# A change to a kernel

A Trainium2 kernel in raw Bass. Each change is traced through the code before it is run; then its result is given, and at the end why.

## The inputs

From the reference program:

~~~python
kernel_name = 'mk_adaln_d2_jaxref_r8_fe24c0'
~~~

The reference program's inputs, by name, type and shape:

~~~text
L0_attn_x: float32 [4, 1024, 128]
L0_attn_W_attn: float32 [128, 384]
L0_attn_b_attn: float32 [384]
L0_attn_W_proj: float32 [128, 128]
L0_attn_b_proj: float32 [128]
L0_ffn_gate_w: float32 [8, 128]
L0_ffn_experts_gate_up: float32 [8, 352, 128]
L0_ffn_experts_down: float32 [8, 128, 176]
L0_ffn_shared_gate_w: float32 [352, 128]
L0_ffn_shared_up_w: float32 [352, 128]
L0_ffn_shared_down_w: float32 [128, 352]
L0_ffn_shared_expert_gate_w: float32 [1, 128]
L0_c: float32 [4, 128]
L0_wmod: float32 [128, 768]
L1_attn_in_W: float32 [128, 128]
L1_attn_in_b: float32 [128]
L1_attn_log_dt: float32 [128]
L1_attn_C: float32 [128, 32, 2]
L1_attn_log_A_real: float32 [128, 32]
L1_attn_A_imag: float32 [128, 32]
L1_attn_D_skip: float32 [128]
L1_attn_glu_W: float32 [256, 128]
L1_attn_glu_b: float32 [256]
L1_attn_out_W: float32 [128, 128]
L1_attn_out_b: float32 [128]
L1_ffn_Wg: float32 [8, 128]
L1_ffn_W1: float32 [8, 352, 128]
L1_ffn_W2: float32 [8, 352, 128]
L1_ffn_W3: float32 [8, 128, 352]
L1_c: float32 [4, 128]
L1_wmod: float32 [128, 768]
~~~

## The kernel

This version passes the check below. Parts that the changes do not touch are left out, as marked.

~~~python
from contextlib import ExitStack
import numpy as np
import concourse.bass as bass
from concourse import mybir
F32 = mybir.dt.float32
BF16 = mybir.dt.bfloat16
U32 = mybir.dt.uint32
ALU = mybir.AluOpType
ACT = mybir.ActivationFunctionType
AX = mybir.AxisListType
P = 128
NB, T, C = 4, 1024, 128
TOK = NB * T
NT = TOK // P
TPB = T // P
ST = 512
NH, HD = 16, 8
# ... lines 18 to 36 left out
def after(eng, sem, n):
    if not (isinstance(n, int) and n <= 0):
        eng.wait_ge(sem, n)
def staged(eng, count, *stages, unroll=2):
    deep = max(delay for delay, f in stages)
# ... lines 42 to 48 left out
class Work:
    pass
# ... lines 51 to 69 left out
def front_phase(nc, w, d, m):
    with ExitStack() as ctx:
        sb = lambda n, s, t=F32: ctx.enter_context(nc.sbuf_tensor(n, s, t))
        ps = lambda n, s, t=F32: ctx.enter_context(nc.psum_tensor(n, s, t))
# ... lines 74 to 90 left out
        pT, pq = ps("pT", [P, ST]), ps("pq", [P, 4, ST])
# ... lines 92 to 108 left out
        with nc.Block() as block:
            @block.sync
            def _(sp):
# ... lines 112 to 115 left out
                def rope_part(u):
                    sp.dma_start(w.rope[:, :, u * ST:(u + 1) * ST], d.rope[:, :, u * ST:(u + 1) * ST]).then_inc(rope_in[u], 16)
# ... lines 118 to 180 left out
            def _(dve):
# ... lines 182 to 184 left out
                def statistics(b):
                    dve.wait_ge(x_in[b], 16)
                    batch_statistics(nc, link, w, b).then_inc(var_done, 1)
                def shifts(b):
                    dve.wait_ge(root_done, b + 1)
                    t = tiles_of(b)
                    link(v.reciprocal(w.rstd[:, t], w.t1[:, t]))
                    v.scalar_tensor_tensor(out=shift[:, t], in0=w.mean[:, t], scalar=-1.0, in1=w.rstd[:, t], op0=ALU.mult,
                                           op1=ALU.mult).then_inc(shifted, 1)
# ... lines 194 to 216 left out
                def turned(s):
# ... lines 218 to 222 left out
                    for n in range(4):
                        dve.wait_ge(qk_ps, 4 * s + n + 1)
                        v.scalar_tensor_tensor(out=raw[u][:, n, :], in0=pq[:, n, :], scalar=w.bqk[:, n:n + 1],
                                               in1=w.rope[:, n // 2, u * ST:(u + 1) * ST], op0=ALU.add, op1=ALU.mult).then_inc(qk_out, 1)
# ... lines 227 to 282 left out
            def _(act):
                def root(b):
                    act.wait_ge(var_done, b + 1)
                    of_batch = w.t1[:, b * TPB:(b + 1) * TPB]
                    nc.scalar.activation(of_batch, of_batch, ACT.Sqrt).then_inc(root_done, 1)
                def norm(s):
                    act.wait_ge(shifted, s // 2 + 1)
                    after(act, tr_done, s - 1)
                    for j in range(4):
                        t = 4 * s + j
                        ins = nc.scalar.activation(xn[s % 2][:, j, :], w.x[:, t, :], ACT.Identity, bias=shift[:, t:t + 1],
                                                   scale=w.rstd[:, t:t + 1])
                    ins.then_inc(norm_done, 1)
                def modulate(s):
# ... lines 297 to 300 left out
                    nc.scalar.activation(hT[s % 2][:], pT[:], ACT.Identity, bias=w.mod[:, 0, s // 2:s // 2 + 1],
                                         scale=w.mod[:, 1, s // 2:s // 2 + 1]).then_inc(h_done, 1)
# ... lines 303 to 359 left out
                def transpose(s):
                    pe.wait_ge(norm_done, s + 1)
                    after(pe, h_done, s)
                    for j in range(4):
                        ins = nc.tensor.transpose(pT[:, j * C:(j + 1) * C], xn[s % 2][:, j, :], w.ident[:])
                    ins.then_inc(tr_done, 1)
# ... lines 366 to 485 left out
def behind(t, m):
# ... lines 487 to 506 left out
def load_quad(sp, w, d, t):
    b, quad, buf = t // NQ, t % NQ, w.qk[t % 4]
    row = 0
    for n, rows in enumerate((3, 2, 1)):
        for side, term, step in ((0, n, 0), (1, 0, C * T)):
            for s in range(2):
# ... lines 513 to 515 left out
                sp.dma_start(buf[lo:lo + rows * HD, side].rearrange("p x t -> p (x t)"), src).then_inc(w.qk_in[t % 4], 16)
        row += rows
def attention_phase(nc, w, d):
    with ExitStack() as ctx:
        sb = lambda n, s, t=F32: ctx.enter_context(nc.sbuf_tensor(n, s, t))
        ps = lambda n, s, t=F32: ctx.enter_context(nc.psum_tensor(n, s, t))
# ... lines 522 to 539 left out
        places = w.powr[:].rearrange("p a g l -> p (a g l)")
# ... lines 541 to 565 left out
        with nc.Block() as block:
# ... lines 567 to 720 left out
            def _(act):
# ... lines 722 to 726 left out
                for t in range(NQUAD):
                    for m, units in enumerate(TITEMS):
# ... lines 729 to 735 left out
                        nc.scalar.activation(prob[:, at:at + len(units), 0:n], slot_of(t, m)[:, :, 0:n], ACT.Exp,
                                             scale=float(HD) ** -0.5).then_inc(exp_done, 1)
# ... lines 738 to 743 left out
            def _(dve):
# ... lines 745 to 797 left out
                for t in range(NQUAD + 1):
                    for m in range(NTI):
                        ring(behind(t, m))
NE = 8
SI = 352
# ... lines 803 to 811 stand in the diff
GU = 2 * P + 112
def chunks_of(width):
    return {176: [128, 48], 352: [128, 128, 96]}[width]
def weights_parts(nc, w, d, layer, ctx, banks_of, freed):
# ... lines 816 to 827 stand in the diff
    ahead = 1 - layer
    place = lambda e: 0 if e == NE else e + ahead
    def load(sp, e):
        if e == NE:
            u, srcs, dn_src = WB, (d.sg, d.su), d.sd
        else:
            u, srcs, dn_src = e % WB, [a[e] for a in ups], down[e]
            if e >= WB:
                sp.wait_ge(w_tr, place(e - WB) + 1)
        if layer == 0 and e < NE:
            sp.wait_ge(zeroed, 1)
            sp.dma_start(rows[u][:, 0:2], srcs[0].rearrange("(k r) c -> r k c", k=2)[0:P]).then_inc(w_in[u], 16)
            sp.dma_start(rows[u][0:48, 2], srcs[0][I + P:2 * I]).then_inc(w_in[u], 16)
            sp.dma_start(rows[u][64:112, 2], srcs[0][P:I]).then_inc(w_in[u], 16)
        else:
            for k, src in enumerate(srcs):
                sp.dma_start(rows[u][:, k], src.rearrange("(n p) c -> p n c", p=R)).then_inc(w_in[u], 16)
        sp.dma_start(dn[u][:, 0:dn_src.shape[1]], dn_src).then_inc(w_in[u], 16)
    def transposes(pe, e):
        u, nk, width = (WB, 2, SI) if e == NE else (e % WB, NK, I)
        pe.wait_ge(w_in[u], 16 * (4 if layer == 0 and e < NE else nk + 1) * (1 if e == NE else e // WB + 1))
        freed(pe, e, w_out)
        up, bank = banks_of(e)
# ... lines 851 to 862 left out
    def copies(act, e):
        nk, width = (2, SI) if e == NE else (NK, I)
        act.wait_ge(w_tr, place(e) + 1)
        if layer == 0 and e < NE:
            act.wait_ge(down_zeroed, 1)
        up, bank = banks_of(e)
# ... lines 869 to 883 left out
def route_parts(nc, w, d, layer, ctx, bank, gate):
# ... lines 885 to 896 left out
    sb = lambda n, s, t=F32: ctx.enter_context(nc.sbuf_tensor(f"{n}_{layer}", s, t))
# ... lines 898 to 902 left out
    ex = sb("ex", [P, NT, 8])
    den = sb("den", [P, NT])
    idx = sb("idx", [P, NT, 8], U32)
    idf = sb("idf", [P, NT, 2])
# ... lines 907 to 914 left out
    shift = sb("shift", [P, NT]) if layer == 1 else None
# ... lines 916 to 918 left out
    ge, jump = sb("ge", [P, MOST, NE]), sb("jump", [P, MOST, NE])
# ... lines 920 to 926 stand in the diff
    lg_ps, lg_out, sub_done, ex_done = sem("lg_ps"), sem("lg_out"), sem("sub_done"), sem("ex_done")
    counted, rank_in, ranked, slots_done = sem("counted"), sem("rank_in"), sem("ranked"), sem("slots_done")
    tails_set, tails_out, done_set = sem("tails_set"), sem("tails_out"), sem("done_set")
    g_ps, s_done, hid_done, d_ps, sh_out = sem("g_ps"), sem("s_done"), sem("hid_done"), sem("d_ps"), sem("sh_out")
# ... lines 931 to 936 stand in the diff
        pg, pd = bank[:, 2:6].rearrange("p (u k) t -> p u k t", k=2), bank[:, 6:8]
# ... lines 938 to 963 left out
    load_weights, transpose_weights, copy_weights, clear_rows, w_read, w_copied = weights_parts(nc, w, d, layer, ctx, banks_of, weights_freed)
# ... lines 965 to 978 left out
    def tail(sp, e):
        if e == 0:
            sp.wait_ge(tails_set, 1)
        at = sp.value_load(w.tail[0:1, e:e + 1], min_val=0, max_val=XROWS - P)
        sp.dma_start(d.xg[layer][bass.ds(at, P), :], w.empty[:, e]).then_inc(tails_out, 16)
    def gpsimd_part(pool):
        if layer == 0:
            clear_rows(pool)
        for k in range(2):
            nc.gpsimd.iota(w.h[k][:, :, C:C + 1].bitcast(U32), pattern=[[2, NT], [0, 1]], base=k,
                           channel_multiplier=2 * NT).then_inc(ids_set, 1)
        pool.wait_ge(ids_set, 2)
    def scatter(pool, n):
        t, k = divmod(n, 2)
        b = t // TPB
        if n % (2 * TPB) == 0:
            pool.wait_ge(h_kept, b + 1)
            pool.wait_ge(slots_done, b + 1)
        nc.gpsimd.indirect_dma_start(out=d.xg[layer], out_offset=bass.IndirectOffsetOnAxis(ap=w.slot[:, k, t:t + 1], axis=0),
                                     in_=w.h[k][:, t, :], in_offset=None).then_inc(scattered[b], 16)
    link = Chain(nc.vector, r_step)
    def tables(dve, wave):
# ... lines 1001 to 1005 left out
        if last:
            link(v.tensor_tensor(off[:], got, first_row[:], ALU.add))
            v.tensor_copy(w.tail[:], off[:]).then_inc(tails_set, 1)
# ... lines 1009 to 1038 left out
        v.tensor_copy(w.tile_expert[:, begin // UN:end // UN], word[:, 0:n // UN]).then_inc(tables_set, 1)
# ... lines 1040 to 1044 left out
        yield
    def vector_part(dve):
        v = nc.vector
        weight = lambda k, b: w.h[k][:, tiles_of(b), C + 1:C + 2].rearrange("p t o -> p (t o)")
        def statistics(b):
            if layer == 1:
                dve.wait_ge(gate.x_done, 2 * b + 2)
            batch_statistics(nc, link, w, b).then_inc(var_done, 1)
        def shifts(b):
            dve.wait_ge(root_done, b + 1)
            t = tiles_of(b)
# ... lines 1056 to 1063 stand in the diff
                v.tensor_tensor(h, h, w.modr[:, 2 * layer, b:b + 1, :].to_broadcast([P, 4, C]), ALU.add).then_inc(h_done, 1)
        def rows(b):
            dve.wait_ge(root_done, b + 1)
            link(v.reciprocal(w.rstd[:, tiles_of(b)], w.t1[:, tiles_of(b)]))
            for u in range(2):
                t0 = b * TPB + 4 * u
                for t in range(t0, t0 + 4):
                    ins = v.tensor_scalar(w.h[0][:, t, 0:C], w.x[:, t, :], w.mean[:, t:t + 1], w.rstd[:, t:t + 1],
                                          ALU.subtract, ALU.mult)
                link(ins)
# ... lines 1074 to 1080 stand in the diff
            dve.wait_ge(lg_out, b + 1)
            for t in range(b * TPB, (b + 1) * TPB):
                ins = v.max(top[:, t, :], lg[:, t, 0:NE])
# ... lines 1084 to 1089 stand in the diff
            link(v.tensor_copy(idf[:, s, :], idx[:, s, 0:2]))
            eb = w.iota[:, 0:NE].rearrange("p (e o) -> p e o", o=1).to_broadcast([P, NE, TPB])
            for k in range(2):
                of_k = idf[:, s, k:k + 1].rearrange("p t o -> p o t").to_broadcast([P, NE, TPB])
                ins = v.tensor_tensor(hot[:, k], eb, of_k, ALU.is_equal)
            link(ins)
            link(v.tensor_tensor(run[b][:, :, 1:TPB + 1], hot[:, 0], hot[:, 1], ALU.add))
            v.tensor_tensor_scan(out=cum[b][:].rearrange("p e t -> p (e t)"), data0=keep_sum[:].rearrange("p e t -> p (e t)"),
                                 data1=run[b][:].rearrange("p e t -> p (e t)"), initial=0.0, op0=ALU.mult,
                                 op1=ALU.add).then_inc(counted, 1)
# ... lines 1100 to 1105 stand in the diff
                dve.wait_ge(ex_done, 2 * b + 2)
                link(v.tensor_scalar(w.shw[:, s], w.shw[:, s], 1.0, None, ALU.add))
                v.reciprocal(w.shw[:, s], w.shw[:, s])
                link(v.tensor_reduce(den[:, s], ex[:, s, :], AX.X, ALU.add))
                link(v.reciprocal(weight(0, b), den[:, s]))
                v.tensor_tensor(weight(1, b), weight(0, b), ex[:, s, 1], ALU.mult)
            else:
                for k in range(2):
                    v.tensor_copy(weight(k, b), top[:, s, k])
            dve.wait_ge(rank_in, b + 1)
            ins = v.tensor_tensor(row[:], rank_ps.rearrange("p (e t) -> p e t", e=NE),
                                  first_row[:].rearrange("p (e o) -> p e o", o=1).to_broadcast([P, NE, TPB]), ALU.add)
            if b in wave_of:
                ins = v.tensor_copy(count[:, wave_of[b]], total_ps)
            ins.then_inc(ranked, 1)
            dve.wait_ge(ranked, b + 1)
            for k in range(2):
                ins = v.tensor_tensor(row_of[:, k], hot[:, k], row[:], ALU.mult)
            link(ins)
            link(v.tensor_reduce(slf[:], row_of[:].rearrange("p k e t -> p k t e"), AX.X, ALU.add))
            v.tensor_copy(w.slot[:, :, s], slf[:]).then_inc(slots_done, 1)
            dve.wait_ge(slots_done, b + 1)
# ... lines 1128 to 1148 left out
        else:
# ... lines 1150 to 1154 left out
            statistics(0)
            gate.gated(dve, 3)
            shifts(0)
            gate.residual(dve, 2)
            normed_rows(0)
            gate.gated(dve, 4)
            gate.residual(dve, 3)
            experts_of(0)
            gate.gated(dve, 5)
            gate.residual(dve, 4)
            places(0)
            statistics(1)
# ... lines 1167 to 1169 left out
            shifts(1)
# ... lines 1171 to 1176 stand in the diff
                    products(s)
            if b in wave_of and b + 1 < NB:
                for step in tables(dve, wave_of[b]):
                    pass
            if b + 1 < NB:
                if b + 2 < NB:
                    statistics(b + 2)
                experts_of(b + 1)
            if layer == 0:
# ... lines 1186 to 1203 stand in the diff
        def transposed(s):
            act.wait_ge(tr_done, s + 1)
            after(act, lg_ps, s - HB + 1)
            nc.scalar.copy(hT[:, s % HB, :], pT).then_inc(hT_done, 1)
        def second_copy(b):
            act.wait_ge(h_done, 2 * b + 2)
            nc.scalar.copy(w.h[1][:, tiles_of(b), 0:C], w.h[0][:, tiles_of(b), 0:C]).then_inc(h_kept, 1)
        def exponentials(b):
# ... lines 1212 to 1214 left out
            act.wait_ge(lg_out, b + 1)
            nc.scalar.activation(w.shw[:, s], lg[:, s, NE], ACT.Exp, scale=-1.0).then_inc(ex_done, 1)
# ... lines 1217 to 1230 left out
        def batch(b):
            transposed(2 * b)
            transposed(2 * b + 1)
            second_copy(b)
            if b + 1 < NB:
                if layer == 1 and b == 0:
                    for s in range(5, 2 * NB):
                        gate.sigmoid(act, s)
                root(b + 1)
                if layer == 1:
                    norm(b + 1)
# ... lines 1242 to 1244 left out
        root(0)
        if layer == 1:
# ... lines 1247 to 1252 stand in the diff
        for b in range(NB):
            for e in WEIGHTS_AT[b][0]:
                if layer == 0:
                    shared(e)
                copy_weights(act, e)
            if b + 1 < NB:
                batch(b + 1)
            for e in WEIGHTS_AT[b][1]:
# ... lines 1261 to 1264 left out
                copy_weights(act, e)
        if layer == 0:
            shared_out(2 * NB - 1)
    def tensor_part(pe):
# ... lines 1269 to 1282 stand in the diff
            ins.then_inc(lg_ps, 1)
        def ranks(b):
            pe.wait_ge(counted, b + 1)
            pe.wait_ge(hT_done, 2 * b + 2)
            nc.tensor.matmul(rank_ps, w.trib[:], run[b][:, :, 1:TPB + 1], start=True, stop=False)
            ins = nc.tensor.matmul(rank_ps, w.onesb[:], cum[b][:, :, 0:TPB], start=False, stop=True)
            if b in wave_of:
                ins = nc.tensor.matmul(total_ps, w.onesb[:], cum[b][:, :, TPB:TPB + 1], start=True, stop=True)
            ins.then_inc(rank_in, 1)
        def up(n):
            m, turn = n % M, turn_of_chunk(n)
            pair_freed(pe, turn, w_copied)
# ... lines 1295 to 1306 left out
        def shared(s):
            if s == 0:
                pe.wait_ge(w_copied, 1)
# ... lines 1310 to 1316 left out
        def batch(b):
            for s in (2 * b, 2 * b + 1):
                transpose(s)
            for s in (2 * b, 2 * b + 1):
                logits(s)
# ... lines 1322 to 1326 left out
        batch(0)
# ... lines 1328 to 1332 left out
        ranks(0)
        if layer == 1:
            gate.gates(pe, 6)
            gate.project(pe, 5)
            gate.gates(pe, 7)
# ... lines 1338 to 1343 stand in the diff
                    shared(e)
                transpose_weights(pe, e)
            if b + 1 < NB:
                batch(b + 1)
            for e in WEIGHTS_AT[b][1]:
                if layer == 0:
                    shared(e)
                if b + 1 < NB:
                    ranks(b + 1)
# ... lines 1353 to 1359 stand in the diff
    return made
def experts_parts(nc, w, d, layer, ctx, bank, routed):
# ... lines 1362 to 1364 left out
    waves = WAVES[layer]
    first_of = {begin: v for v, begin in enumerate([0] + [end for b, end in waves[:-1]])}
    sb = lambda n, s, t=F32: ctx.enter_context(nc.sbuf_tensor(f"{n}_{layer}", s, t))
    sem = lambda n: semaphore_of(nc, ctx, f"{n}_{layer}")
    xt = [sb(f"xt{u}", [P, XW]) for u in range(UN)]
# ... lines 1370 to 1373 left out
    else:
        free = w.y[:].rearrange("p a b c -> p (a b c)")
# ... lines 1376 to 1384 stand in the diff
    pads_set, hid_set, gate_laid, up_laid = sem("pads_set"), sem("hid_set"), sem("gate_laid"), sem("up_laid")
    sh_gated, sh_added = sem("sh_gated"), sem("sh_added")
    in_ps, in_T, up_ps, s_done, hid_done, dn_ps, y_done = (
        sem("ein_ps"), sem("ein_T"), sem("eup_ps"), sem("es_done"), sem("ehid_done"), sem("edn_ps"), sem("ey_done"))
    def expert_reader(eng):
        words, reached = {}, []
        def expert(n):
            if n in first_of and n not in reached:
                reached.append(n)
                eng.wait_ge(routed.tables_set, 2 * first_of[n] + 2)
            if n // UN not in words:
                words[n // UN] = eng.value_load(w.tile_expert[0:1, n // UN:n // UN + 1], min_val=0, max_val=8 ** UN - 1)
            return (words[n // UN] >> (3 * (n % UN))) & (NE - 1)
        return expert
    def sync_part(sp):
        rows = d.xg[layer].rearrange("(i p) c -> i p c", p=P)
        for n in range(NSLOT):
            if n in first_of:
                wave = first_of[n]
                sp.wait_ge(routed.tables_set, 2 * wave + 2)
                if wave == len(waves) - 1:
                    sp.wait_ge(routed.tails_out, 16 * NE)
                for b in range(waves[wave - 1][0] + 1 if wave else 0, waves[wave][0] + 1):
                    sp.wait_ge(w.scattered[layer][b], 16 * 2 * TPB)
# ... lines 1409 to 1425 stand in the diff
            act.wait_ge(in_ps, n + 1)
            after(act, up_ps, n - 3)
            nc.scalar.copy(xT[n % 4][:], pT[n % 2]).then_inc(in_T, 1)
# ... lines 1429 to 1432 left out
        def silu(n):
# ... lines 1434 to 1439 left out
                ins = nc.scalar.activation(sg[n % 2][:].rearrange("p m c -> p (m c)"), pg[n % 2][:, 0:M * P], ACT.Silu)
# ... lines 1441 to 1449 stand in the diff
                if layer == 1:
                    lay_up(n + 2)
            if 0 <= n + 1 < NSLOT:
# ... lines 1453 to 1458 stand in the diff
            after(dve, up_ps, n - WST + 1)
            e = expert(n)
            of_e = w.up[:, bass.ds(e, 1)][:, 0, 0, :]
            nc.vector.tensor_copy(up_at[n % WST][:, 0:of_e.shape[-1]], of_e).then_inc(gate_laid, 1)
# ... lines 1463 to 1470 stand in the diff
            else:
# ... lines 1472 to 1477 left out
        def added(b):
# ... lines 1479 to 1484 stand in the diff
            for u in range(WST):
# ... lines 1486 to 1499 stand in the diff
                    dve.wait_ge(routed.sh_out, 2 * NB)
                (gated, added)[(n // 8 - 1) % 2]((n // 8 - 1) // 2)
    def tensor_part(pe):
# ... lines 1503 to 1509 stand in the diff
            pe.wait_ge(gate_laid, n + 1)
# ... lines 1511 to 1521 left out
            ins.then_inc(up_ps, 1)
# ... lines 1523 to 1535 stand in the diff
            if n + 1 == 0:
                pe.wait_ge(routed.w_copied, NE + 1 - layer)
                if layer == 0:
                    pe.wait_ge(routed.sh_out, 2 * NB)
                else:
                    pe.wait_ge(pads_set, 1)
            if 0 <= n + 1 < NSLOT:
# ... lines 1543 to 1548 stand in the diff
    return made
def outputs_of(d, s):
    rows = d.yk[0:2 * TOK, :].rearrange("(p t k) c -> p (t k c)", t=NT, k=2)
    return rows[:, s * 4 * 2 * C:(s + 1) * 4 * 2 * C]
def combine_parts(nc, w, d, ctx):
    sem = lambda n: semaphore_of(nc, ctx, n)
    gat = [w.h[s // 4][:].rearrange("p t c -> p (t c)")[:, s % 4 * 2 * ST:(s % 4 + 1) * 2 * ST] for s in range(2 * NB)]
# ... lines 1556 to 1577 left out
    made = Work()
    made.sync, made.vector, made.scalar = sync_part, vector_part, scalar_part
    return made
def first_sum(nc, w, d, ctx):
# ... lines 1582 to 1598 left out
    def statistics(dve, b):
        dve.wait_ge(x_done, 2 * b + 2)
        batch_statistics(nc, link, w, b).then_inc(var_done, 1)
    made = Work()
    made.load, made.combine, made.statistics, made.x_done, made.var_done = load, combine, statistics, x_done, var_done
    return made
def layer_phase(nc, w, d, m, layer):
    with ExitStack() as ctx:
        bank = ctx.enter_context(nc.psum_tensor(f"banks_{layer}", [P, 8, ST], F32))
        gate = gate_parts(nc, w, d, m, ctx, bank) if layer == 1 else None
        routed = route_parts(nc, w, d, layer, ctx, bank, gate)
# ... lines 1610 to 1612 left out
        with nc.Block() as block:
            @block.sync
            def _(sp):
                routed.sync(sp)
                experts.sync(sp)
                for u in range(UN):
                    sp.wait_ge(w.y_out[layer][u], 16 * (NSLOT // UN))
# ... lines 1620 to 1626 left out
            def _(pool):
                if layer == 0:
                    experts.clear(pool)
                routed.gpsimd(pool)
                ahead = 2 * NT if layer == 0 else ROWS_AHEAD
                for n in range(ahead):
# ... lines 1633 to 1640 stand in the diff
                experts.vector(dve)
                if layer == 0:
                    w.first.combine(dve, 0)
                    w.first.combine(dve, 1)
                    w.first.statistics(dve, 0)
# ... lines 1646 to 1648 left out
            def _(act):
                routed.scalar(act)
# ... lines 1651 to 1654 left out
            def _(pe):
                routed.tensor(pe)
# ... lines 1657 to 1659 left out
CG = P // NSTATE
# ... lines 1661 to 1670 left out
def s4_parameter_parts(nc, w, d, m, ctx, pm, px, spare, px_read):
    glub, inb, outb, dskip, cols = m.glub, m.inb, m.outb, m.dskip, m.cols
    sb = lambda n, s, t=F32: ctx.enter_context(nc.sbuf_tensor(n, s, t))
# ... lines 1674 to 1679 left out
    half_pi, own = sb("half_pi", [P, 1]), sb("own", [P, 2, CG])
    powr = w.powr
    third = [w.qk[2 + k][:].rearrange("p s x t -> p (s x t)").bitcast(F32) for k in range(2)]
# ... lines 1683 to 1809 left out
    def sines(act, n):
# ... lines 1811 to 1814 left out
        nc.scalar.activation(im, im, ACT.Sin, scale=TWO_PI).then_inc(sin_done, 1)
        nc.scalar.activation(re, re, ACT.Sin, scale=-TWO_PI, bias=half_pi[:]).then_inc(sin_done, 1)
# ... lines 1817 to 1823 left out
    def scalar(act, s, place):
        if (s, place) == (2, 1):
            act.wait_ge(c_step, 1)
            nc.scalar.activation(ex[:, 0, :], cols[:, R_, :], ACT.Exp)
            nc.scalar.activation(ex[:, 1, :], cols[:, R_, :], ACT.Exp, scale=float(P)).then_inc(e_done, 1)
        for n in MAGNITUDES.get((s, place), ()):
            magnitudes(act, n)
        if (s, place) == (5, 0):
            act.wait_ge(c_step, 5)
            nc.scalar.activation(zz[:], tt[:], ACT.Sin, scale=TWO_PI).then_inc(e_done, 1)
# ... lines 1834 to 1843 left out
    def phases(dve):
        v = nc.vector
        v.memset(own[:], 0.0).then_inc(own_clear, 1)
# ... lines 1847 to 1886 left out
    made = Work()
    made.loads, made.coefficient_loads, made.rates, made.gpsimd = loads, coefficient_loads, rates, gpsimd
    made.stored_behind, made.powers_kept, made.kernel_kept = stored_behind, powers_kept, kernel_kept
    made.coefficient_columns, made.weights, made.tensor, made.scalar = coefficient_columns, weights, tensor, scalar
    made.exponentials, made.phases, made.coefficients = exponentials, phases, coefficients
    return made
def s4_core(nc, w, d, m):
# ... lines 1894 to 1896 left out
    with ExitStack() as ctx:
        sb = lambda n, s, t=F32: ctx.enter_context(nc.sbuf_tensor(n, s, t))
# ... lines 1899 to 1906 left out
        bank = ctx.enter_context(nc.psum_tensor("s4_banks", [P, 8, ST], F32))
# ... lines 1908 to 1919 left out
        x_done, var_done, combine, statistics = w.first.x_done, w.first.var_done, w.first.combine, w.first.statistics
        shifted, norm_done, turn_ps, turn_out = sem("shifted4"), sem("norm4"), sem("turn_ps"), sem("turn_out")
        tz_in = [sem(f"tz_in{n}") for n in range(NI)]
        t_ps, y_ps, y_out = sem("t_ps"), sem("y_ps"), sem("y_out4")
        y_st = [sem(f"y_st{u}") for u in range(2)]
        with nc.Block() as block:
            @block.sync
            def _(sp):
# ... lines 1928 to 1943 left out
                for n in range(NI):
                    sp.wait_ge(y_out, n + 1)
# ... lines 1946 to 1950 left out
            def _(dve):
                v = nc.vector
                link = Chain(dve, i_step)
                def shifts(b):
                    dve.wait_ge(root_done, b + 1)
                    t = slice(b * TPB, (b + 1) * TPB)
                    link(v.reciprocal(w.rstd[:, t], w.t1[:, t]))
                    v.scalar_tensor_tensor(out=shift[:, t], in0=w.mean[:, t], scalar=-1.0, in1=w.rstd[:, t], op0=ALU.mult,
                                           op1=ALU.mult).then_inc(shifted, 1)
# ... lines 1960 to 2035 left out
            def _(act):
                def root(b):
                    of_batch = w.t1[:, b * TPB:(b + 1) * TPB]
                    act.wait_ge(var_done, b + 1)
                    nc.scalar.activation(of_batch, of_batch, ACT.Sqrt).then_inc(root_done, 1)
                def norm(b):
                    act.wait_ge(shifted, b + 1)
                    act.wait_ge(x_done, b + 5)
                    for t in range(b * TPB, (b + 1) * TPB):
                        ins = nc.scalar.activation(h[:, t, :], w.x[:, t, :], ACT.Identity, bias=shift[:, t:t + 1],
                                                   scale=w.rstd[:, t:t + 1])
                    ins.then_inc(norm_done, 1)
                def transposed(s):
                    act.wait_ge(tr_done, s + 1)
                    after(act, u_ps, s - 1)
                    nc.scalar.activation(hT[s % 2], bank[:, s % 2, :], ACT.Identity, bias=w.mod1[:, 0, s // 2:s // 2 + 1],
                                         scale=w.mod1[:, 1, s // 2:s // 2 + 1]).then_inc(hT_done, 1)
                def turned(n):
                    for a in range(2):
                        act.wait_ge(turn_ps, 2 * n + a + 1)
                        nc.scalar.copy(vr[:, n, a].rearrange("p g l -> p (g l)"), bank[:, 4 + (2 * n + a) % 4, :]).then_inc(turn_out, 1)
                def gelu(n):
                    act.wait_ge(y_ps, n + 1)
                    after(act, y_st[n % 2], 16 * (n // 2))
                    nc.scalar.activation(yl[n % 2], bank[:, (4 + n) % 8, :].rearrange("p (g l) -> p g l", g=GI), ACT.Gelu).then_inc(y_out, 1)
# ... lines 2061 to 2075 left out
                def transpose(s):
                    pe.wait_ge(norm_done, s // 2 + 1)
                    after(pe, hT_done, s - 1)
                    for j in range(4):
                        ins = nc.tensor.matmul(bank[:, s % 2, j * C:(j + 1) * C], h[:, 4 * s + j, :], w.flip[:], start=True, stop=True)
                    ins.then_inc(tr_done, 1)
# ... lines 2082 to 2142 left out
def gate_parts(nc, w, d, m, ctx, bank):
    gluT, glub = m.gluT, m.glub
    sb = lambda n, s, t=F32: ctx.enter_context(nc.sbuf_tensor(n, s, t))
# ... lines 2146 to 2154 left out
    def load(sp, s):
        sp.dma_start(yT[s], d.yt[:, s * ST:(s + 1) * ST]).then_inc(y_in[s], 16)
# ... lines 2157 to 2185 left out
    made = Work()
    made.load, made.gates, made.project, made.sigmoid, made.gated, made.residual = load, gates, project, sigmoid, gated, residual
    made.x_done = x_done
    return made
def program(nc, d):
    d.qk = nc.dram_tensor("qk", [2, NB, 3, C, T], BF16, kind="Internal").ap()
    d.xg = [nc.dram_tensor(f"xg{layer}", [XROWS, XW], F32, kind="Internal").ap() for layer in range(2)]
    d.yk = nc.dram_tensor("yk", [2 * TOK + 2 * NE * P, C], F32, kind="Internal").ap()
# ... lines 2194 to 2198 left out
    with ExitStack() as ctx:
        sb = lambda n, shape, t=F32: ctx.enter_context(nc.sbuf_tensor(n, shape, t))
# ... lines 2201 to 2215 left out
        w.y_out = [[ctx.enter_context(nc.semaphore(f"tile_out{u}_{layer}")) for u in range(UN)] for layer in range(2)]
# ... lines 2217 to 2224 left out
        w.qk = [operands.enter_context(nc.sbuf_tensor(f"qk{b}", [P, 2, 2, T], BF16)) for b in range(4)]
# ... lines 2226 to 2231 left out
        w.powr = operands.enter_context(nc.sbuf_tensor("powr", [P, 2, NG, LW], F32))
# ... lines 2233 to 2245 left out
        w.tile_row, w.tail = sb("tile_row", [P, NSLOT], mybir.dt.int32), sb("tail", [P, NE], mybir.dt.int32)
        sums = ExitStack()
        w.first = first_sum(nc, w, d, sums)
        for layer in range(2):
# ... lines 2250 to 2304 left out
~~~

## The check

Each version is built for the chip and then run in the instruction-level simulator with its race detector on. The run must end, and the outputs must be finite and agree with the reference within bounds. A version can fail by a data race, a semaphore race, a deadlock, NaN or inf, wrong values, a read of memory that it has not written, or a refusal by the build. The simulator fills memory that was never written with NaN and refuses most reads of bytes that still belong to an earlier tile.

## Change 1, to the kernel above

~~~diff
--- before.py
+++ after.py
@@ -803,9 +803,11 @@
 XW = C + 2
 NSLOT = 2 * NT + NE
 UN = 8
-WAVES = [[(2, 40), (NB - 1, NSLOT)], [(1, 24), (2, 40), (NB - 1, NSLOT)]]
-TAILS_AT = 24
-ROWS_AHEAD = 40
+WAVES = [[(2, 40), (NB - 1, NSLOT)], [(0, 8), (1, 24), (2, 40), (NB - 1, NSLOT)]]
+TAILS_AT = (24, 32)
+LAST_TABLE_AT = (4, 24)
+DEEP = (UN, 3 * UN)
+ROWS_AHEAD = 32
 RTILES = NT + 1
 EMPTY = NE * RTILES
 XROWS = (EMPTY + NE) * P
@@ -816,12 +818,18 @@
     I = (176, 352)[layer]
     NK = layer + 1
     R = 88
-    WB = 4
+    WB = 4 + 2 * layer
     sb = lambda n, s, t=F32: ctx.enter_context(nc.sbuf_tensor(f"{n}_w{layer}", s, t))
     sem = lambda n: semaphore_of(nc, ctx, f"{n}_w{layer}")
-    rows = [sb(f"rows{u}", [P, 3, C] if layer == 0 and u < WB else [R, 2, 4, C]) for u in range(WB + 1 - layer)]
+    own = WB + 1 if layer == 0 else 4
+    rows = [sb(f"rows{u}", [P, 3, C] if layer == 0 and u < WB else [R, 2, 4, C]) for u in range(own)]
     zeroed, down_zeroed = sem("w_zeroed"), sem("down_zeroed")
-    dn = [sb(f"dn{u}", [P, 352]) for u in range(WB + 1 - layer)]
+    dn = [sb(f"dn{u}", [P, 352]) for u in range(own)]
+    if layer == 1:
+        free = w.y[:].rearrange("p a b c -> p (a b c)")
+        for u in range(2):
+            rows.append(free[0:R, u * 8 * C:(u + 1) * 8 * C].rearrange("p (k n c) -> p k n c", k=2, n=4))
+            dn.append(free[:, 2 * 8 * C + u * 352:2 * 8 * C + (u + 1) * 352])
     w_in = [sem(f"w_in{u}") for u in range(WB + 1 - layer)]
     w_tr, w_out = sem("w_tr"), sem("w_out")
     ups, down = ((d.gu0,), d.dn0) if layer == 0 else ((d.w1, d.w2), d.w3)
@@ -920,7 +928,7 @@
     te, tr, word = sb("te", [P, MOST]), sb("tr", [P, MOST]), sb("word", [P, MOST // UN])
     pT, pl = bank[:, 0], bank[:, 1]
     logits_ps, router_ps = pl[:, 0:TPB * NR], pl[:, 0:NR]
-    rank_ps, total_ps = pT[:, 0:TPB * NE], pT[:, TPB * NE:TPB * NE + NE]
+    rank_ps, total_ps = pl[:, P:P + TPB * NE], pl[:, P + TPB * NE:P + TPB * NE + NE]
     r_in, r_tr, r_step = sem("r_in"), sem("r_tr"), sem("r_step")
     var_done, root_done, h_done, tr_done, hT_done, h_kept = (sem("var_done"), sem("root_done"), sem("h_done"),
                                                             sem("tr_done"), sem("hT_done"), sem("h_kept"))
@@ -931,6 +939,7 @@
     ids_set, rt_done, tables_set = sem("ids_set"), sem("rt_done"), sem("tables_set")
     shifted, norm_done = sem("shifted"), sem("norm_done")
     scattered = w.scattered[layer]
+    made = Work()
     if layer == 0:
         sg = [sb(f"sg{u}", [P, ST]) for u in range(2)]
         hid = [sb(f"hid{u}", [P, ST]) for u in range(2)]
@@ -1056,8 +1065,8 @@
             link(v.reciprocal(w.rstd[:, t], w.t1[:, t]))
             v.scalar_tensor_tensor(out=shift[:, t], in0=w.mean[:, t], scalar=-1.0, in1=w.rstd[:, t], op0=ALU.mult,
                                    op1=ALU.mult).then_inc(shifted, 1)
-        def normed_rows(b):
-            for u in range(2):
+        def normed_rows(b, halves=(0, 1)):
+            for u in halves:
                 dve.wait_ge(norm_done, 2 * b + u + 1)
                 h = w.h[0][:, b * TPB + 4 * u:b * TPB + 4 * u + 4, 0:C]
                 link(v.tensor_tensor(h, h, w.modr[:, 2 * layer + 1, b:b + 1, :].to_broadcast([P, 4, C]), ALU.mult))
@@ -1074,7 +1083,7 @@
                 h = w.h[0][:, t0:t0 + 4, 0:C]
                 link(v.tensor_tensor(h, h, w.modr[:, 2 * layer + 1, b:b + 1, :].to_broadcast([P, 4, C]), ALU.mult))
                 v.tensor_tensor(h, h, w.modr[:, 2 * layer, b:b + 1, :].to_broadcast([P, 4, C]), ALU.add).then_inc(h_done, 1)
-        def experts_of(b):
+        def choice(b):
             s = tiles_of(b)
             dve.wait_ge(lg_ps, 2 * b + 2)
             v.tensor_copy(lg[:, s, :], logits_ps.rearrange("p (t r) -> p t r", r=NR)).then_inc(lg_out, 1)
@@ -1084,6 +1093,7 @@
             link(ins)
             if layer == 0:
                 v.tensor_tensor(ex[:, s, :], top[:, s, :], top[:, s, 0:1].to_broadcast([P, TPB, 8]), ALU.subtract).then_inc(sub_done, 1)
+            yield
             for t in range(b * TPB, (b + 1) * TPB):
                 ins = v.max_index(idx[:, t, :], top[:, t, :], lg[:, t, 0:NE])
             link(ins)
@@ -1100,6 +1110,10 @@
             if b + 1 < NB:
                 dve.wait_ge(counted, b + 1)
                 link(v.tensor_copy(run[b + 1][:, :, 0:1], cum[b][:, :, TPB:TPB + 1]))
+            yield
+        def experts_of(b):
+            for step in choice(b):
+                pass
         def places(b):
             s = tiles_of(b)
             if layer == 0:
@@ -1171,6 +1185,43 @@
             gate.residual(dve, 6)
             gate.residual(dve, 7)
             normed_rows(1)
+            for step in tables(dve, 0):
+                pass
+            statistics(2)
+            experts_of(1)
+            shifts(2)
+            places(1)
+            second = tables(dve, 1)
+            third = tables(dve, 2)
+            def beside(n):
+                if n == -2:
+                    normed_rows(2)
+                if n in (-1, 0):
+                    next(second)
+                    next(second)
+                if n == 1:
+                    statistics(3)
+                    made.choice2 = choice(2)
+                if n == 3:
+                    next(made.choice2)
+                if n == 4:
+                    next(made.choice2)
+                    shifts(3)
+                if n == 6:
+                    places(2)
+                if n in (7, 8):
+                    normed_rows(3, (n - 7,))
+                if n in (9, 10):
+                    next(third)
+                    next(third)
+                if n == 11:
+                    made.choice3 = choice(3)
+                if n in (12, 13):
+                    next(made.choice3)
+                if n == 15:
+                    places(3)
+            made.beside_vector = beside
+            return
         for b in range(NB):
             if layer == 0:
                 for s in WEIGHTS_AT[b][0]:
@@ -1186,18 +1237,16 @@
                 for s in WEIGHTS_AT[b][1]:
                     products(s)
             if b + 1 < NB:
-                if layer == 1 and b + 2 < NB:
-                    shifts(b + 2)
                 places(b + 1)
                 if b + 2 < NB:
-                    (rows, normed_rows)[layer](b + 2)
+                    rows(b + 2)
     def scalar_part(act):
         def root(b):
             act.wait_ge(var_done, b + 1)
             nc.scalar.activation(w.t1[:, tiles_of(b)], w.t1[:, tiles_of(b)], ACT.Sqrt).then_inc(root_done, 1)
-        def norm(b):
+        def norm(b, halves=(0, 1)):
             act.wait_ge(shifted, b + 1)
-            for t in range(b * TPB, (b + 1) * TPB):
+            for t in range(b * TPB + 4 * halves[0], b * TPB + 4 * halves[-1] + 4):
                 ins = nc.scalar.activation(w.h[0][:, t, 0:C], w.x[:, t, :], ACT.Identity, bias=shift[:, t:t + 1], scale=w.rstd[:, t:t + 1])
                 if t % 4 == 3:
                     ins.then_inc(norm_done, 1)
@@ -1247,6 +1296,35 @@
             norm(0)
             gate.sigmoid(act, 4)
         batch(0)
+        if layer == 1:
+            for e in range(3):
+                copy_weights(act, e)
+            transposed(2)
+            transposed(3)
+            second_copy(1)
+            for e in range(3, 6):
+                copy_weights(act, e)
+            root(2)
+            norm(2)
+            for e in range(6, NE):
+                copy_weights(act, e)
+            def beside(n):
+                if n == -1:
+                    second_copy(2)
+                if n == 1:
+                    transposed(4)
+                    transposed(5)
+                if n == 2:
+                    root(3)
+                if n in (5, 6):
+                    norm(3, (n - 5,))
+                if n == 9:
+                    second_copy(3)
+                if n == 10:
+                    transposed(6)
+                    transposed(7)
+            made.beside_scalar = beside
+            return
         if layer == 0:
             copy_weights(act, NE)
             exponentials(0)
@@ -1269,14 +1347,13 @@
         def transpose(s):
             pe.wait_ge(h_done, s + 1)
             after(pe, hT_done, s)
-            after(pe, ranked, s // 2)
             for j in range(4):
                 ins = nc.tensor.transpose(pT[:, j * C:(j + 1) * C], w.h[0][:, 4 * s + j, 0:C], w.ident[:])
             ins.then_inc(tr_done, 1)
         def logits(s):
             b, u = s // 2, s % 2
             pe.wait_ge(hT_done, s + 1)
-            after(pe, lg_out, b)
+            after(pe, ranked, b)
             for j in range(4):
                 at = (4 * u + j) * NR
                 ins = nc.tensor.matmul(logits_ps[:, at:at + NR], hT[:, s % HB, j * C:(j + 1) * C], w.rt[:], start=True, stop=True)
@@ -1338,6 +1415,33 @@
             gate.project(pe, 6)
             gate.project(pe, 7)
             pe.wait_ge(gate.x_done, 2 * NB)
+            for e in range(3):
+                transpose_weights(pe, e)
+            batch(1)
+            for e in range(3, 6):
+                transpose_weights(pe, e)
+            ranks(1)
+            for e in range(6, NE):
+                transpose_weights(pe, e)
+            def beside(n):
+                if n == 0:
+                    transpose(4)
+                    transpose(5)
+                if n == 2:
+                    logits(4)
+                    logits(5)
+                if n == 5:
+                    ranks(2)
+                if n == 9:
+                    transpose(6)
+                    transpose(7)
+                if n == 11:
+                    logits(6)
+                    logits(7)
+                if n == 14:
+                    ranks(3)
+            made.beside_tensor = beside
+            return
         for b in range(NB):
             for e in WEIGHTS_AT[b][0]:
                 if layer == 0:
@@ -1353,7 +1457,6 @@
                 transpose_weights(pe, e)
         if layer == 0:
             down(NU - 1)
-    made = Work()
     made.sync, made.gpsimd, made.vector, made.scalar, made.tensor = sync_part, gpsimd_part, vector_part, scalar_part, tensor_part
     made.scatter, made.tables, made.tail, made.tails_out = scatter, tables, tail, tails_out
     made.tables_set, made.ranked, made.w_read, made.w_copied, made.sh_out = tables_set, ranked, w_read, w_copied, sh_out
@@ -1376,9 +1479,13 @@
         up_at = [free[:, u * 2 * M * P:(u + 1) * 2 * M * P] for u in range(WST)]
         hid = [free[:, (2 * WST + u) * M * P:(2 * WST + u + 1) * M * P].rearrange("p (m c) -> p m c", m=M) for u in range(WST)]
     sg = [sb(f"esg{u}", [P, M, P]) for u in range(2)]
-    yo = [sb(f"yo{u}", [P, C]) for u in range(UN)]
-    place = sb("place", [P, UN], U32)
-    pT, pd = [bank[:, 0, 0:P], bank[:, 6, 0:P]], [bank[:, 1, 0:C], bank[:, 7, 0:C]]
+    deep = DEEP[layer]
+    yo = [sb(f"yo{u}", [P, C])[:] for u in range(UN)]
+    if layer == 1:
+        behind = w.v[:].rearrange("p a b c -> p (a b c)")[:, 2 * ST:2 * ST + (deep - UN) * C]
+        yo += [behind[:, u * C:(u + 1) * C] for u in range(deep - UN)]
+    place = sb("place", [P, deep], U32)
+    pT, pd = [bank[:, k, 0:P] for k in ((0, 6), (6, 6))[layer]], [bank[:, k, 0:C] for k in ((1, 7), (7, 7))[layer]]
     pg, pu = [bank[:, 2], bank[:, 4]], [bank[:, 3], bank[:, 5]]
     x_in = [sem(f"xin{u}") for u in range(UN)]
     y_out = w.y_out[layer]
@@ -1409,17 +1516,19 @@
             after(sp, y_done, n - UN + 1)
             at = sp.value_load(w.tile_row[0:1, n:n + 1], min_val=0, max_val=EMPTY + NE - 1)
             sp.dma_start(xt[n % UN][:], rows[bass.ds(at, 1)][0]).then_inc(x_in[n % UN], 16)
-            if TAILS_AT <= n < TAILS_AT + NE:
-                routed.tail(sp, n - TAILS_AT)
+            if TAILS_AT[layer] <= n < TAILS_AT[layer] + NE:
+                routed.tail(sp, n - TAILS_AT[layer])
     def clear(pool):
         for u in range(WST):
             ins = pool.memset(hid[u][:, 1, :], 0.0)
         ins.then_inc(hid_set, 1)
     def scatter(pool, n):
-        u = n % UN
+        u = n % deep
         pool.wait_ge(y_done, n + 1)
+        if deep > UN:
+            after(pool, y_out[n % UN], 16 * (n // UN))
         nc.gpsimd.indirect_dma_start(out=d.yk, out_offset=bass.IndirectOffsetOnAxis(ap=place[:, u:u + 1], axis=0),
-                                     in_=yo[u][:], in_offset=None).then_inc(y_out[u], 16)
+                                     in_=yo[u], in_offset=None).then_inc(y_out[n % UN], 16)
     def scalar_part(act):
         expert = expert_reader(act)
         def x_copy(n):
@@ -1441,9 +1550,12 @@
             ins.then_inc(s_done, 1)
         def y_copy(n):
             act.wait_ge(dn_ps, n + 1)
-            after(act, y_out[n % UN], 16 * (n // UN))
-            nc.scalar.activation(yo[n % UN][:], pd[n % 2], ACT.Copy, scale=xt[n % UN][:, C + 1:C + 2]).then_inc(y_done, 1)
-        act.wait_ge(routed.ranked, NB)
+            after(act, y_out[n % UN], 16 * ((n - deep) // UN + 1))
+            nc.scalar.activation(yo[n % deep], pd[n % 2], ACT.Copy, scale=xt[n % UN][:, C + 1:C + 2]).then_inc(y_done, 1)
+        if layer == 0:
+            act.wait_ge(routed.ranked, NB)
+        else:
+            act.wait_ge(routed.w_copied, NE)
         for n in range(-2, NSLOT + 1):
             if 0 <= n + 2 < NSLOT:
                 x_copy(n + 2)
@@ -1453,6 +1565,8 @@
                 silu(n + 1)
             if 0 <= n - 1 < NSLOT:
                 y_copy(n - 1)
+            if layer == 1:
+                routed.beside_scalar(n)
     def vector_part(dve):
         expert = expert_reader(dve)
         def lay_gate(n):
@@ -1463,8 +1577,8 @@
         def product(n):
             dve.wait_ge(s_done, n + 1)
             after(dve, dn_ps, n - WST + 1)
-            after(dve, y_out[n % UN], 16 * (n // UN))
-            nc.vector.tensor_copy(place[:, n % UN:n % UN + 1], xt[n % UN][:, C:C + 1].bitcast(U32))
+            after(dve, y_out[n % UN], 16 * ((n - deep) // UN + 1))
+            nc.vector.tensor_copy(place[:, n % deep:n % deep + 1], xt[n % UN][:, C:C + 1].bitcast(U32))
             if layer == 0:
                 nc.vector.tensor_tensor(hid[n % WST][:, 0, :], sg[n % 2][:, 0, :], pg[n % 2][:, P:2 * P], ALU.mult)
                 ins = nc.vector.tensor_tensor(hid[n % WST][0:48, 1, :], sg[n % 2][0:48, 1, :], pg[n % 2][0:48, 2 * P:3 * P], ALU.mult)
@@ -1479,6 +1593,7 @@
             dve.wait_ge(sh_gated, b + 1)
             of_batch = slice(b * TPB, (b + 1) * TPB)
             nc.vector.tensor_tensor(w.x[:, of_batch, :], w.x[:, of_batch, :], w.sh[:, of_batch, :], ALU.add).then_inc(sh_added, 1)
+        dve.wait_ge(routed.w_copied, NE + 1 - layer)
         if layer == 0:
             dve.wait_ge(hid_set, 1)
         else:
@@ -1486,14 +1601,15 @@
                 for k in range(2):
                     ins = nc.vector.memset(up_at[u][:, k * M * P + 352:(k + 1) * M * P], 0.0)
             ins.then_inc(pads_set, 1)
-        dve.wait_ge(routed.w_copied, NE + 1 - layer)
         table = routed.tables(dve, len(waves) - 1)
         for n in range(-2, NSLOT):
             if 0 <= n + 2 < NSLOT:
                 lay_gate(n + 2)
             if 0 <= n + 1 < NSLOT:
                 product(n + 1)
-            if 4 <= n < 8:
+            if layer == 1:
+                routed.beside_vector(n)
+            if LAST_TABLE_AT[layer] <= n < LAST_TABLE_AT[layer] + 4:
                 next(table)
             if layer == 0 and 8 <= n and n % 8 == 0:
                 if n == 8:
@@ -1503,7 +1619,7 @@
         expert = expert_reader(pe)
         def t_in(n):
             pe.wait_ge(x_in[n % UN], 16 * (n // UN + 1))
-            after(pe, in_T, n - 1)
+            after(pe, in_T, n - 1 + layer)
             nc.tensor.transpose(pT[n % 2], xt[n % UN][:, 0:C], w.ident[:]).then_inc(in_ps, 1)
         def up(n):
             pe.wait_ge(in_T, n + 1)
@@ -1523,13 +1639,16 @@
         def down(n):
             e = expert(n)
             pe.wait_ge(hid_done, n + 1)
-            after(pe, y_done, n - 1)
+            after(pe, y_done, n - 1 + layer)
             wt = w.down[:, bass.ds(e, 1)][:, 0]
             for m, cw in enumerate(cols):
                 cw = P if layer == 0 else cw
                 ins = nc.tensor.matmul(pd[n % 2], hid[n % WST][0:cw, m, :], wt[0:cw, m, :], start=m == 0, stop=m == M - 1)
             ins.then_inc(dn_ps, 1)
-        pe.wait_ge(routed.ranked, NB)
+        if layer == 0:
+            pe.wait_ge(routed.ranked, NB)
+        else:
+            pe.wait_ge(routed.w_copied, NE)
         for n in range(-2, NSLOT + 1):
             if 0 <= n + 2 < NSLOT:
                 t_in(n + 2)
@@ -1543,6 +1662,8 @@
                 up(n + 1)
             if 0 <= n - 1 < NSLOT:
                 down(n - 1)
+            if layer == 1:
+                routed.beside_tensor(n)
     made = Work()
     made.sync, made.scatter, made.vector, made.scalar, made.tensor = sync_part, scatter, vector_part, scalar_part, tensor_part
     made.clear, made.sh_added = clear, sh_added
@@ -1633,8 +1754,9 @@
                     routed.scatter(pool, n)
                 for n in range(NSLOT):
                     experts.scatter(pool, n)
-                    if ahead + n < 2 * NT:
-                        routed.scatter(pool, ahead + n)
+                    for r in (ahead + 2 * n, ahead + 2 * n + 1):
+                        if r < 2 * NT:
+                            routed.scatter(pool, r)
             @block.vector
             def _(dve):
                 routed.vector(dve)
~~~

### Trace

1. Hunks in order.
- Constants: `WAVES[1]` gains `(0, 8)`. `TAILS_AT`, `LAST_TABLE_AT` and `DEEP` = (8, 24) are per layer. `ROWS_AHEAD` goes from 40 to 32.
- `weights_parts`: `WB` is 6 in layer 1, and slots 4 and 5 are views of `w.y`.
- `rank_ps`, `total_ps` move from bank 0 to bank 1, columns 128 to 199. `made` is created earlier.
- Vector part: `normed_rows` takes halves, `experts_of` becomes the generator `choice`, and layer 1 gets `beside(n)`.
- Scalar part: `norm` takes halves; layer 1 gets a straight sequence and `beside(n)`.
- Tensor part: `transpose` loses its `ranked` wait, `logits` waits on `ranked` instead of `lg_out`, and layer 1 gets `beside(n)`.
- Experts: layer 1 has 24 `yo` and `place` slots (16 of them in `w.v`), one bank each for `pT` (6) and `pd` (7), changed `y_out`, `in_T`, `y_done` waits and start waits, and the beside calls.
- Pool: two row scatters follow each expert scatter.

2. Waves. NSLOT = 72 and the layer 1 boundaries are 0, 8, 24, 40. Batch 0 has 2048 rows over 8 experts, so at least (2048 - 8*127)/128, which is 8 full tiles. Eight early slots are justified. `tile_expert` words cover 8 slots and every boundary is a multiple of 8. The size of `MOST` stands in a line left out.

3. Weights. `rows` has 4 + 2 entries and `w_in` has 6. The second use of slot 0 is e = 6, which waits `w_tr` 1, and the transposes wait 16*3*(e // 6 + 1) = 96. The views use 2048 + 704 = 2752 columns of `w.y`. Could the pads or `lay_gate` overwrite them early? The moved `dve.wait_ge(routed.w_copied, NE + 1 - layer)` asks for 8 before the memset. Earlier users of `w.y` and its size are not printed.

4. Bank 1. Logits take columns from 0 and ranks start at 128. A batch's logits are written after `after(pe, ranked, b)`, so the DVE has finished reading the preceding batch's ranks. `ranks(b)` waits `counted` b + 1, which follows the logits copy. The Trainium skill's PSUM page says `first_mm` clears the bits of a whole bank; no group is open across these points, so that does no harm. In layer 0 the old `transpose` already waited `ranked`, so the new wait adds no cycle there.

5. Single `pT` and `pd`. `after(pe, in_T, n)` in layer 1 lets slot n be written after `x_copy(n - 1)`, and `y_done` n does the same for `pd`. Could these alone lock? At PE n = 1, `t_in(3)` needs `in_T` 3, that is `x_copy(2)`, which ACT does at n = 0. They do not lock.

6. `yo` depth 24. `y_copy(23)` waits 16*((23-24)//8+1) = 0, and `y_copy(24)` waits 16, the end of scatter 0. The semaphore is shared by slots 0, 8, 16, but `after(pool, y_out[n % UN], 16 * (n // UN))` leaves only one scatter in flight on it. So a count of 16 can come only from scatter 0.

7. Layer 1 before the expert loop. ACT: copies 0 to 2, `transposed(2)`, `transposed(3)`, `second_copy(1)`, copies 3 to 5, `root(2)`, `norm(2)`, copies 6 and 7. PE: weights 0 to 2, `batch(1)`, weights 3 to 5, `ranks(1)`, weights 6 and 7. DVE: `tables(0)`, `statistics(2)`, `experts_of(1)`, `shifts(2)`, `places(1)`. In `batch(1)`, `transpose(3)` waits `hT_done` 3 from `transposed(2)`, whose earlier ACT work needs only weights 0 to 2, already issued by PE. This part advances and leaves `hT_done` = 4.

8. Expert loop, first trips. At n = -2 PE issues `t_in(0)`, ACT `x_copy(0)`, and DVE runs `normed_rows(2)`, bringing `h_done` to 6. At n = -1 come `t_in(1)`, `up(0)`, `x_copy(1)`, `silu(0)`, `product(0)`, `second_copy(2)`. At n = 0 PE issues `t_in(2)`, so `in_ps` reaches 3, then `up(1)`, and calls `routed.beside_tensor(0)`.

9. Does `beside(0)` on PE finish? It runs `transpose(4)` and then `transpose(5)`. Each starts with `after(pe, hT_done, s)`, since both fill the same `pT` in bank 0. `transpose(4)` needs 4 and goes. `transpose(5)` needs `hT_done` 5, which only `transposed(4)` gives.

10. When does ACT reach `transposed(4)`? Its `beside` has it under `if n == 1`, and `routed.beside_scalar(n)` ends the trip. Trip n = 1 begins with `x_copy(n + 2)` = `x_copy(3)`, whose line is `act.wait_ge(in_ps, n + 1)`, that is 4.

11. Who gives `in_ps` its fourth increment? `t_in(3)`, issued on PE in trip n = 1. PE is held in trip n = 0 at `transpose(5)`, with `in_ps` = 3. So PE waits for ACT's `transposed(4)`, and ACT waits for PE's `t_in(3)`. Could PE pass the blocked instruction? The Trainium skill's TensorE page allows only LDWEIGHTS to be pulled ahead; matmuls stay in program order, and ScalarE is strict FIFO. Here both streams are also stopped at explicit semaphore waits. The cycle is closed.

12. Could another engine raise either count? `hT_done` is incremented in the printed lines only by `transposed`, and `logits` and `ranks` count it as one per s. `in_ps` comes only from `t_in`. Neither can be met.

13. Remaining places. `transpose(6)`, `transpose(7)` at PE n = 9 against `transposed(6)` at ACT n = 10 repeat the pattern: `x_copy(12)` needs `t_in(12)` of PE trip 10. On Pool, batch 2 rows wait `slots_done` 3 after expert scatter 0; `places(2)` comes at n = 6, and 24 output slots cover the delay. Tails start at slot 32 and need the last table of trips 24 to 27, which loads up to 31 feed.

14. Weighing. The unseen history of `w.y` and `w.v` leaves a possible race, but no printed line shows one. The PE and ACT cycle at trip 0 against trip 1 of layer 1 is independent of timing and data. The forecast is a deadlock.

Verdict before the run: it deadlocks (chance of passing: 4 in 100).

### Result

The version deadlocked.

~~~text
DeadlockException: Deadlock detected!
simulate(): machine quiescent with 26 timeline(s) still parked — deadlock:
  core 0 I-17241: parked on SemWait { wait: SyncWait { sync_type: semaphore, id: 249, ant_name: Some("ey_done_1"), wait_mode: sem_ge_imm, wait_value: Some(1), wait_reg: None }, receive_overhead_ns: 0 }
  core 0 I-18440: parked on SemWait { wait: SyncWait { sync_type: semaphore, id: 249, ant_name: Some("ey_done_1"), wait_mode: sem_ge_imm, wait_value: Some(1), wait_reg: None }, receive_overhead_ns: 8 }
  core 0 I-19257: parked on SemWait { wait: SyncWait { sync_type: semaphore, id: 252, ant_name: Some("es_done_1"), wait_mode: sem_ge_imm, wait_value: Some(3), wait_reg: None }, receive_overhead_ns: 7 }
[cut]
~~~

## Trying a fix

Steps 9 to 12 found it. PE never leaves trip 0, so `up(2)` and `silu(2)` are missing: `es_done_1` waits for 3; `ey_done_1` waits for 1. The message is cut before other waits. ACT's `transposed` calls must join PE's trips, 0 and, by step 13, 9.

~~~diff
--- before.py
+++ after.py
@@ -1312,5 +1312,5 @@
                 if n == -1:
                     second_copy(2)
-                if n == 1:
+                if n == 0:
                     transposed(4)
                     transposed(5)
@@ -1321,5 +1321,5 @@
                 if n == 9:
                     second_copy(3)
-                if n == 10:
+                if n == 9:
                     transposed(6)
                     transposed(7)
~~~

ACT now reaches `transposed(4)` after `x_copy(2)` and `silu(1)`, both fed by PE work issued before its `transpose(4)`. In trip 9 `x_copy(11)`, `silu(10)`, `y_copy(8)` and `second_copy(3)` are likewise fed earlier. The later waits on `ranked`, `counted` and `lg_ps` follow in order. The `lg_ps` count in `transposed` rests on `HB`, likely at least 2. The main risk is a hidden race on `w.y` or `w.v`, whose earlier users are left out. Chance of passing: 72 in 100.

The patched version passed the check.

The pass confirms that moving both `transposed` pairs ends the deadlock; it was not run on a chip, and neither hunk was tested alone. The patch cures the fault and gives up the one-trip lag of ACT; PE's waits at `transpose(5)` and `transpose(7)` inside trips 0 and 9 stay, and can now be met. "must join PE's trips" is too strong: by the printed lines, `transpose(5)` and `transpose(7)` one trip later on PE would also do (not run). `second_copy(3)` is fed by DVE's `h_done`, not PE. `HB` was a guess.

## Why change 1 failed

The rule comes from the code: each stream stops at its explicit waits, so a stream may not wait for the drain of a buffer while that drain stands behind a wait that the same stream feeds only later. A drain in a later trip is no fault by itself; here `transpose(5)` waited for it before `t_in(3)`. Before the change, layer 1's routing transposes and their copies stood ahead of the expert loop, which began at `ranked` NB, so no `t_in` or `x_copy` stood between them. A chip would hang too, because those waits can never be met (not run).

The trace in hindsight. The forecast of a deadlock was right, and steps 8 to 12 decided it. Step 13's second fault was real in the failing version, though PE never reached it in that run; the patched version does not have it. Step 2 on `MOST` and step 3 on earlier users of `w.y` rested on left-out lines. The deadlock itself says nothing of those doubts; the patched version keeps those lines and passed in the simulator.

To carry over. When work is slotted into per-trip hooks of several in-order engine streams, list for each wait the trip and position of its producer, and check that no chain of waits and stream order, the loop's own semaphores included, leads back to its start. A second fill of a single buffer, which waits for the drain of the first, is one such wait.
